# A change to a kernel

A Trainium2 kernel in raw Bass. Each change is traced through the code before it is run; then its result is given, and at the end why.

## The inputs

From the reference program:

~~~python
kernel_name = 'mk_flamingo_gated_d1_seqx_r4_1efb4c'
~~~

The reference program's inputs, by name, type and shape:

~~~text
x: float32 [8, 256, 512]
ctx_512: float32 [8, 256, 128]
g_xattn: float32 [1]
g_ffn: float32 [1]
L0_xattn_q_norm_w: float32 [512]
L0_xattn_k_norm_w: float32 [128]
L0_xattn_w_out: float32 [512, 512]
L0_ffn_A: float32 [64, 16, 512]
L0_ffn_B: float32 [64, 512, 16]
L0_ffn_W: float32 [512, 512]
L0_ffn_bias: float32 [512]
~~~

## The kernel

This version passes the check below. Parts that the changes do not touch are left out, as marked.

~~~python
import numpy as np
import concourse.bass as bass
from concourse import mybir
from contextlib import ExitStack
F32 = mybir.dt.float32
F32R = mybir.dt.float32r
BF16 = mybir.dt.bfloat16
ALU = mybir.AluOpType
ACT = mybir.ActivationFunctionType
AX = mybir.AxisListType
P = 128
BATCHES, SEQ, DIM = 8, 256, 512
TILES = SEQ // P
HEADS, KV = 16, 4
HD = DIM // HEADS
GROUP = HEADS // KV
CTX = KV * HD
CHUNKS = DIM // P
ADAPTERS, RANK, TOPK = 64, 16, 4
PER_CHUNK = P // RANK
ROUTES = ADAPTERS // PER_CHUNK
EPS = 1e-5
SCALE = HD ** -0.5
NEG = -1e30
LOWEST = -3.0e38
SHIFT_ROW = 3 * HD
CONST_COLS = {}
# ... lines 28 to 32 left out
N_CONST = _at
N_KEPT = CONST_COLS["mask"][1]
BANKS = 6
def _unit_order():
    u = [("F", "yT", 0), ("F", "yT", 1)]
    for v in range(4):
        u += [("A", "scores", 4 * v + k) for k in range(4)] + [("F", "vecs", v)]
    u += [("A", "maxT", 0), ("F", "ssq", 0), ("F", "normT", 0)]
    u += [("A", "st", n) for n in range(4)]
    u += [("F", "maskT", 0)] + [("A", "st", n) for n in range(4, 6)]
    u += [("F", "spread", v) for v in range(4)] + [("A", "st", n) for n in range(6, 12)]
    u += [("A", "pv", 0), ("A", "pv", 1), ("N", "qkT", 0), ("N", "qkT", 1), ("N", "qkT", 2), ("F", "vsum", 0)]
    u += [("A", "pv", 2), ("A", "pv", 3), ("A", "proj", 0), ("A", "proj", 1)]
    return u
UNITS = _unit_order()
PLACE = {(kind, n): at for at, (_, kind, n) in enumerate(UNITS)}
def bank_of(kind, n):
    return PLACE[(kind, n)] % BANKS
def held_before(kind, n, here, before):
    at = PLACE[(kind, n)]
    for k in range(at - 1, -1, -1):
        if k % BANKS == at % BANKS and UNITS[k][0] in here:
            return (*UNITS[k], 0)
    for k in range(len(UNITS) - 1, -1, -1):
        if k % BANKS == at % BANKS and UNITS[k][0] in before:
            return (*UNITS[k], 1)
    return None
def build(nc, a):
    ctx = ExitStack()
    with ctx:
        def sb(name, shape, dt=F32):
            return ctx.enter_context(nc.sbuf_tensor(name, [P, *shape], dt))
        def sem(name):
            return ctx.enter_context(nc.semaphore(name))
# ... lines 67 to 80 left out
        x_next = sb("x_next", [TILES, DIM])
# ... lines 82 to 85 left out
        q_cos = sb("q_cos", [TILES, DIM])
        q_sin = sb("q_sin", [TILES, DIM])
# ... lines 88 to 99 left out
        roped = sb("roped", [TILES, DIM])
# ... lines 101 to 103 left out
        aggr = sb("aggr", [TILES, 2])
        k_stats = sb("k_stats", [TILES, 6])
        k_aggr = sb("k_aggr", [TILES, 2])
        rms = sb("rms", [2, TILES])
# ... lines 108 to 120 left out
        k_hi, k_lo = roped[:, 0, 0:SEQ], roped[:, 0, SEQ:2 * SEQ]
# ... lines 122 to 134 left out
        stage = [x_out[:, :, :].rearrange("p a b -> p (a b)"),
                 spread[:, :, :].rearrange("p a b -> p (a b)").bitcast(F32),
                 *(nc.alloc_sbuf_tensor_at(f"in_yT_{k}", [P, PIECE], F32, offset=y_arena + 4 * PIECE * k)[:, :]
                   for k in range(2)),
                 *(probs1[:, g, :, :].rearrange("p k c -> p (k c)") for g in range(1, KV))]
        banks = [ctx.enter_context(nc.psum_tensor(f"bank{k}", [P, 512], F32)) for k in range(BANKS)]
        acc = [ctx.enter_context(nc.psum_tensor(f"acc{t}", [P, 512], F32)) for t in range(TILES)]
        def bank(kind, n):
            return banks[bank_of(kind, n)]
        PER = dict(
# ... lines 145 to 154 left out
        ONCE = ("const_loaded", "trig_loaded", "expand_loaded", "vectors_loaded", "gates_loaded", "w_hi_done",
                "w_lo_by_pool", "w_lo_by_dve", *(f"w{s}_loaded" for s in range(len(stage))), "tables", "gated", "constants", "expand_ready", "fills", "exponents")
        S = {k: sem(k) for k in (*PER, *ONCE)}
        def wait(eng, name, batch, done=None):
            eng.wait_ge(S[name], PER[name] * batch + (PER[name] if done is None else done))
        def settled_wait(eng, name, batch, done=None):
            value = PER[name] * batch + (PER[name] if done is None else done)
            if not isinstance(batch, int):
                value = eng.compute_val(value)
                eng.wait_ge(S[name], 1)
            eng.wait_ge(S[name], value)
        def split_lo(eng, c):
            s = c % len(stage)
            eng.wait_ge(S["w_hi_done"], c + 1)
            ins = eng.tensor_tensor(w_part(w_lo, c), stage[s], w_part(w_hi, c).bitcast(F32), ALU.subtract)
            if c == X_OUT_LAST:
                ins.then_inc(S["x_out_free"], 32)
            else:
                ins.then_inc(S["w_lo_by_pool" if c in LO_BY_POOL else "w_lo_by_dve"], 1)
        def wait_split(eng, c):
            if c == X_OUT_LAST:
                eng.wait_ge(S["x_out_free"], 32)
            elif c in LO_BY_POOL:
                eng.wait_ge(S["w_lo_by_pool"], LO_BY_POOL.index(c) + 1)
            else:
                eng.wait_ge(S["w_lo_by_dve"], LO_BY_DVE.index(c) + 1)
        def wait_all_split(eng):
            eng.wait_ge(S["x_out_free"], 32)
            eng.wait_ge(S["w_lo_by_pool"], len(LO_BY_POOL) - 1)
            eng.wait_ge(S["w_lo_by_dve"], len(LO_BY_DVE))
        READ = {"yT": lambda n: ("yT_lo_ready", n + 1), "scores": lambda n: ("maxed", 2 * n + 2),
                "vecs": lambda n: ("vecs_ready", n + 1), "ssq": lambda n: ("ssqT_ready", 1),
# ... lines 187 to 192 left out
        AHEAD = {"A": 0, "F": -1, "N": 1}
        def tile_of(u):
            return (u, 0, 0) if u < KV else ((u - KV) // 2, 1 - (u - KV) % 2, 1)
        def chain(eng, name, batch):
            count = [0]
            def did(ins, last=False):
                count[0] += 1
                assert count[0] <= PER[name]
                ins.then_inc(S[name], 1)
            def settle():
                wait(eng, name, batch, count[0])
            return did, settle
        def halves(ap, s):
            return ap.rearrange("p (g n s d) -> p g n s d", g=KV, s=2, d=HD // 2)[:, :, :, s, :]
        def run(eng, step):
            step(-1, "NX", "")
            step(0, "ANX", "N")
            with eng.Fori(1, BATCHES - 2) as i:
                step(i, "FANX", "AN")
            step(BATCHES - 2, "FAN", "FAN")
            step(BATCHES - 1, "FA", "FAN")
            step(BATCHES, "F", "FA")
        block = ctx.enter_context(nc.Block())
        @block.sync
        def _(sp):
            def load_values(b):
                sp.dma_start(values[:, :, :], a["ctx"][b].rearrange("(t p) c -> p t c", p=P)
                             ).then_inc(S["values_loaded"], 16)
            def load_res(b):
                sp.dma_start(x_res[:, :, :], a["x"][b].rearrange("(t p) c -> p t c", p=P)
                             ).then_inc(S["res_loaded"], 16)
            def step(i, here, before):
# ... lines 225 to 247 left out
                if "N" in here:
                    wait(sp, "qk_lo_ready", i + 1)
                    for g in range(KV):
                        rows = slice(g * HD, (g + 1) * HD)
# ... lines 252 to 264 left out
        def _(pe):
            def step(i, here, before):
                def take(kind, n, implied=None):
                    held = held_before(kind, n, here, before)
                    if held:
                        stage_, k, m, ago = held
                        name, count = READ[k](m)
                        if name != implied:
                            wait(pe, name, i + AHEAD[stage_] - ago, count)
                    return bank(kind, n)
                def products(out, terms, name, first=True, last=True):
                    for k, (l, r) in enumerate(terms):
                        ins = nc.tensor.matmul(out, l, r, start=(first and k == 0),
                                               stop=(last and k == len(terms) - 1), skip_group_check=True)
                    if name:
                        ins.then_inc(S[name], 1)
                f, n = i - 1, i + 1
                def y_transposed(t):
                    wait(pe, "y_ready", f, t + 1)
                    ps = take("yT", t)
                    for c in range(CHUNKS):
                        ins = nc.tensor.transpose(ps[:, c * P:(c + 1) * P], scratch[:, t, c * P:(c + 1) * P], ident)
                    ins.then_inc(S["yT_done"], 1)
                def scores(u):
                    if u in (0, 2, 4, 6):
                        wait(pe, f"stacked{u // 2}", i)
                    ps = take("scores", u)
                    t = u // (HEADS // 2)
                    for k in range(2):
                        h = 2 * (u % (HEADS // 2)) + k
                        ins = nc.tensor.matmul(ps[:, k * SEQ:(k + 1) * SEQ],
                                               q_stack[0:SHIFT_ROW, h, t * P:(t + 1) * P],
                                               k_stack[0:SHIFT_ROW, h // GROUP, :], start=True, stop=True)
                    ins.then_inc(S["scores_done"], 1)
                def adapter_vecs(v):
# ... lines 300 to 302 left out
                    for k in range(2):
# ... lines 304 to 307 left out
                        products(out, terms[:2 * CHUNKS], None, last=False)
                        if v == 0 and k == 0:
                            wait(pe, "yT_lo_ready", f)
                        products(out, terms[2 * CHUNKS:], "vecs_done" if k else None, first=False)
                def squared_norms():
                    wait(pe, "squared", f)
                    ps = take("ssq", 0)
                    for parity in range(2):
                        for q in range(4):
                            ins = nc.tensor.matmul(ps[q * HD:(q + 1) * HD, 0:SEQ],
                                                   pick[:, parity * HD:(parity + 1) * HD],
                                                   squares[:, 2 * q + parity, :], start=(parity == 0),
                                                   stop=(parity == 1), skip_group_check=True)
                    ins.then_inc(S["ssq_done"], 1)
                def norms_transposed():
                    wait(pe, "ssqT_ready", f)
                    ps = take("normT", 0)
                    for t in range(TILES):
                        ins = nc.tensor.transpose(ps[:, t * P:(t + 1) * P], ssqT[:, t * P:(t + 1) * P], ident)
                    ins.then_inc(S["normT_done"], 1)
                def maxima_transposed():
                    wait(pe, "maxed", i)
                    ps = take("maxT", 0)
                    nc.tensor.transpose(ps[0:TILES * HEADS, 0:P], maxima[:, :], ident).then_inc(S["maxT_done"], 1)
                def base(t, start, end):
                    toks = slice(t * P, (t + 1) * P)
                    terms = [(y[:, c, toks], w[:, c, :]) for y, w in
                             ((yT_hi, w_hi["w"]), (yT_lo, w_hi["w"]), (yT_hi, w_lo["w"])) for c in range(CHUNKS)]
                    products(acc[t][:, :], terms[start:end], None, first=(start == 0), last=False)
                def scores_T(u):
                    if u == 0:
                        wait(pe, "shift_stacked", i)
                    ps = take("st", u)
                    g, kb, t = tile_of(u)
                    nc.tensor.matmul(ps[:, :], k_stack[0:SHIFT_ROW + 1, g, kb * P:(kb + 1) * P],
                                     q_stack[0:SHIFT_ROW + 1, g * GROUP:(g + 1) * GROUP, t * P:(t + 1) * P],
                                     start=True, stop=True).then_inc(S["st_done"], 1)
                def mask_transposed():
                    wait(pe, "routed", f)
                    ps = take("maskT", 0)[:, :].bitcast(BF16)
                    for t in range(TILES):
                        ins = nc.tensor.transpose(ps[:, t * P:(t + 1) * P], chosen[:, t, :], ident_bf[:, :])
                    ins.then_inc(S["maskT_done"], 1)
                def mask_spread(v):
                    if v == 0:
                        wait(pe, "chosenT_ready", f)
                    ps = take("spread", v)
                    for k in range(2):
                        ins = nc.tensor.matmul(ps[:, k * SEQ:(k + 1) * SEQ], expand[:, 2 * v + k, :], chosenT[:, :],
                                               start=True, stop=True)
                    ins.then_inc(S["spread_done"], 1)
                def attend(u):
                    t, with_values = u // 2, u % 2
                    if u == 0:
                        wait(pe, "values_loaded", i)
                    if not with_values:
                        wait(pe, "masked", i, 4 * (t + 1))
                        wait(pe, "exp_done", i, (4, 12)[t])
                    ps = take("pv", u)
                    for kb in range(t + 1):
                        for g in range(KV):
                            pr = probs1[:, g, kb, :] if t else probs0[:, g, :]
                            l = values[:, kb, g * HD:(g + 1) * HD] if with_values else ones[:, :]
                            ins = nc.tensor.matmul(ps[g * HD:(g + 1) * HD, :], l, pr, start=(kb == 0),
                                                   stop=(kb == t), skip_group_check=True)
                    ins.then_inc(S["pv_done"], 1)
                def chosen_sum():
                    wait(pe, "vsum_ready", f)
                    ps = take("vsum", 0)
                    nc.tensor.matmul(ps[:, 0:SEQ], spread_sum, ssqT[:, :], start=True, stop=True
                                     ).then_inc(S["vsum_done"], 1)
                def qk_transposed(u):
                    if u < TILES:
                        wait(pe, "q_roped", n, u + 1)
                    else:
                        wait(pe, "k_roped", n)
                    ps = take("qkT", u)
                    for c in range(CHUNKS if u < TILES else TILES):
                        src = roped[:, u, c * P:(c + 1) * P] if u < TILES else k_rope[:, c, :]
                        ins = nc.tensor.transpose(ps[:, c * P:(c + 1) * P], src, ident)
                    ins.then_inc(S["qkT_done"], 1)
                def project(t):
                    wait(pe, "o_hi_ready", i, t + 1)
                    ps = take("proj", t)
                    terms = [(o[:, t, c * P:(c + 1) * P], w[:, c, :]) for o, w in
                             ((o_hi, w_hi["o"]), (o_hi, w_lo["o"]), (o_lo, w_hi["o"])) for c in range(CHUNKS)]
                    products(ps[:, :], terms[:2 * CHUNKS], None, last=False)
                    wait(pe, "o_lo_ready", i, t + 1)
                    products(ps[:, :], terms[2 * CHUNKS:], "proj_done", first=False)
                def delta(t):
                    toks = slice(t * P, (t + 1) * P)
                    for k in range(2):
                        if t == 0:
                            wait(pe, "u_hi_ready", f, k + 1)
                        products(acc[t][:, :], [(u_hi[:, j, toks], w[:, j, :]) for w in (w_hi["b"], w_lo["b"])
                                                for j in range(4 * k, 4 * k + 4)], None, first=False, last=False)
                    if t == 0:
                        wait(pe, "u_lo_ready", f)
                    products(acc[t][:, :], [(u_lo[:, j, toks], w_hi["b"][:, j, :]) for j in range(ROUTES)],
                             "acc_done", first=False)
                if here == "NX":
                    pe.wait_ge(S["const_loaded"], 16)
                    pe.wait_ge(S["constants"], 1)
                    pe.wait_ge(S["fills"], 5)
                F, A, N = "F" in here, "A" in here, "N" in here
                if F:
                    y_transposed(0)
                    y_transposed(1)
                for v in range(4):
                    if A:
                        for k in range(4):
                            scores(4 * v + k)
                    if F:
                        adapter_vecs(v)
                if F:
                    base(0, 0, 4)
                if A:
                    maxima_transposed()
                if F:
                    squared_norms()
                    base(0, 4, 12)
                    norms_transposed()
                if A:
                    for u in range(4):
                        scores_T(u)
                if F:
                    base(1, 0, 4)
                    mask_transposed()
                if A:
                    for u in range(4, 6):
                        scores_T(u)
                if F:
                    for v in range(4):
                        mask_spread(v)
                    base(1, 4, 12)
                if A:
                    for u in range(6, 12):
                        scores_T(u)
                    attend(0)
                    attend(1)
                if N:
                    for u in range(3):
                        qk_transposed(u)
                if F:
                    chosen_sum()
                if A:
                    attend(2)
                    attend(3)
                if here == "ANX":
                    wait_all_split(pe)
                    pe.wait_ge(S["expand_ready"], 1)
                if A:
                    project(0)
                    project(1)
                if F:
                    delta(0)
# ... lines 464 to 466 left out
        def _(act):
            def load_x(n):
                nc.scalar.dma_start(x_next[:, :, :], a["x"][n].rearrange("(t p) c -> p t c", p=P)
                                    ).then_inc(S["x_loaded"], 16)
                nc.scalar.dma_start(ctx_next[:, :, :], a["ctx"][n].rearrange("(t p) c -> p t c", p=P)
                                    ).then_inc(S["ctx_loaded"], 16)
            def load_weights(c):
                s = c % len(stage)
                if c >= len(stage):
                    wait_split(act, c - len(stage))
                nc.scalar.dma_start(stage[s], a["weights"][c]).then_inc(S[f"w{s}_loaded"], 16)
            def split_hi(c):
                act.wait_ge(S[f"w{c % len(stage)}_loaded"], 16 * (c // len(stage) + 1))
                nc.scalar.copy(w_part(w_hi, c), stage[c % len(stage)]).then_inc(S["w_hi_done"], 1)
            def step(i, here, before):
                f, n = i - 1, i + 1
                def exponentials(u):
                    g, kb, t = tile_of(u)
                    to = probs1[:, g, kb, :] if t else probs0[:, g, :]
                    wait(act, "st_done", i, u + 1)
                    nc.scalar.activation(to, bank("st", u)[:, :], ACT.Exp).then_inc(S["exp_done"], 1)
                def quotient_hi(t):
                    wait(act, "quotient_ready", i, t + 1)
                    nc.scalar.copy(o_hi[:, t, :], scratch[:, 1, :]).then_inc(S["o_hi_ready"], 1)
                if here == "NX":
                    load_x(0)
                    act.wait_ge(S["const_loaded"], 16)
                    for c in range(len(stage)):
                        load_weights(c)
                    for c in range(3):
                        split_hi(c)
                if here == "ANX":
                    act.wait_ge(S["expand_loaded"], 16)
                    nc.scalar.copy(expand[:, :, :].rearrange("p j c -> p (j c)"), expand_f
                                   ).then_inc(S["expand_ready"], 1)
                    act.wait_ge(S["gates_loaded"], 48)
                    nc.scalar.activation(gates[:, :], gates[:, :], ACT.Tanh).then_inc(S["gated"], 1)
                    for c in range(3, len(W_PIECES)):
                        if len(stage) <= c + 4 < len(W_PIECES):
                            load_weights(c + 4)
                        split_hi(c)
                if "F" in here:
                    for t in range(TILES):
                        wait(act, "yT_done", f, t + 1)
                        nc.scalar.copy(yT_hi[:, :, t * P:(t + 1) * P],
                                       bank("yT", t)[:, :].rearrange("p (c q) -> p c q", c=CHUNKS)
                                       ).then_inc(S["yT_hi_ready"], 1)
                    for v in range(4):
                        ps = bank("vecs", v)[:, :].rearrange("p (k t) -> p k t", k=2)
                        wait(act, "vecs_done", f, v + 1)
                        nc.scalar.activation(squares[:, 2 * v:2 * v + 2, :], ps, ACT.Square).then_inc(S["squared"], 1)
                        if v == 0 and "A" in here:
                            for g in range(KV):
                                wait(act, f"stacked{g}", i)
                        nc.scalar.copy(vecs[:, 2 * v:2 * v + 2, :], ps).then_inc(S["vecs_ready"], 1)
                if "A" in here:
                    wait(act, "maxT_done", i)
                    nc.scalar.mul(minus_max[0:TILES * HEADS, :].bitcast(F32R), bank("maxT", 0)[0:TILES * HEADS, 0:P],
                                  -1.0).then_inc(S["minus_ready"], 1)
                if "F" in here:
                    wait(act, "ssq_done", f)
                    nc.scalar.copy(ssqT[:, :], bank("ssq", 0)[:, 0:SEQ]).then_inc(S["ssqT_ready"], 1)
                if "A" in here:
                    for u in range(4):
                        exponentials(u)
                if "F" in here:
                    wait(act, "maskT_done", f)
                    nc.scalar.copy(chosenT[:, :], bank("maskT", 0)[:, :].bitcast(BF16)[:, 0:SEQ]
                                   ).then_inc(S["chosenT_ready"], 1)
                if here == "ANX":
                    wait_all_split(act)
                if "A" in here:
                    for u in range(4, 6):
                        exponentials(u)
                if "F" in here:
                    for v in range(4):
                        wait(act, "spread_done", f, v + 1)
                        nc.scalar.copy(spread[:, 2 * v:2 * v + 2, :],
                                       bank("spread", v)[:, :].rearrange("p (k t) -> p k t", k=2)
                                       ).then_inc(S["spread_ready"], 1)
                if "A" in here:
                    for u in range(6, 12):
                        exponentials(u)
                if "N" in here:
                    for t in range(TILES):
                        wait(act, "qkT_done", n, t + 1)
                        if t == 0 and "F" in here:
                            wait(act, "vsum_ready", f)
                        nc.scalar.copy(q_hi[:, :, t * P:(t + 1) * P].bitcast(F32R),
                                       bank("qkT", t)[:, :].rearrange("p (c q) -> p c q", c=CHUNKS)
                                       ).then_inc(S["qk_hi_ready"], 1)
                    wait(act, "qkT_done", n)
                    nc.scalar.copy(k_hi.bitcast(F32R), bank("qkT", 2)[:, 0:SEQ]).then_inc(S["qk_hi_ready"], 1)
                if "F" in here:
                    wait(act, "vsum_done", f)
                    nc.scalar.copy(v_hi[:, :], bank("vsum", 0)[:, 0:SEQ]).then_inc(S["v_hi_ready"], 1)
                if "A" in here:
                    quotient_hi(0)
                if "X" in here:
                    wait(act, "k_roped", n)
                    load_x(n + 1)
                if "A" in here:
                    quotient_hi(1)
            run(act, step)
        @block.vector
        def _(dve):
            def tables():
                cos, sin = (trig[:, k * TILES * HD:(k + 1) * TILES * HD] for k in range(2))
                todo = []
                for heads, w, to_cos, to_sin in ((HEADS, qw_b, q_cos, q_sin), (KV, kw_b, k_cos, k_sin)):
                    hd = HD // 2
                    for t in range(TILES):
                        at = lambda ap, s: ap.rearrange("p (h s d) -> p h s d", h=heads, s=2)[:, :, s, :]
                        wide = lambda ap, s: ap[:, t * HD + s * hd:t * HD + (s + 1) * hd].unsqueeze(1).broadcast_to(
                            [P, heads, hd])
                        for s in range(2):
                            todo.append((at(to_cos[:, t, :], s), at(w, s), wide(cos, s)))
                            todo.append((at(to_sin[:, t, :], s), at(w, 1 - s), wide(sin, s)))
                for out, l, r in todo:
                    dve.tensor_tensor(out, l, r, ALU.mult).then_inc(S["tables"], 1)
                return len(todo)
            def statistics(n):
                did, settle = chain(dve, "stat_step", n)
                wait(dve, "x_loaded", n)
                for t in range(TILES):
                    did(dve.bn_stats(stats[:, t, :], x_next[:, t, :]))
                wait(dve, "ctx_loaded", n)
                for t in range(TILES):
                    did(dve.bn_stats(k_stats[:, t, :], ctx_next[:, t, :]))
                settled_wait(dve, "stat_step", n, 4)
                for t in range(TILES):
                    did(dve.bn_aggr(aggr[:, t, :], stats[:, t, :]))
                    did(dve.bn_aggr(k_aggr[:, t, :], k_stats[:, t, :]))
                settle()
                did(dve.tensor_scalar(rms[:, 0, :], aggr[:, :, 1], HD * (1.0 + EPS), HD * EPS * EPS,
                                      ALU.mult, ALU.add))
                did(dve.tensor_tensor(rms[:, 1, :], k_aggr[:, :, 0], k_aggr[:, :, 0], ALU.mult))
                settle()
                dve.scalar_tensor_tensor(out=rms[:, 1, :], in0=k_aggr[:, :, 1], scalar=EPS, in1=rms[:, 1, :],
                                         op0=ALU.add, op1=ALU.add).then_inc(S["rms_ready"], 1)
            normed, product = scratch[:, 0, :], scratch[:, 1, :]
            def rotate_queries(n, t):
                out = roped[:, t, :].rearrange("p (n g d) -> p g n d", n=GROUP, g=KV)
                heads = lambda ap: ap.rearrange("p (g n d) -> p g n d", g=KV, n=GROUP)
                if t == 0:
                    wait(dve, "rooted", n)
                dve.tensor_scalar(normed, x_next[:, t, :], aggr[:, t, 0:1], rms[:, 0, t:t + 1],
                                  ALU.subtract, ALU.mult).then_inc(S["q_step"], 1)
                wait(dve, "q_step", n, 4 * t + 1)
                dve.tensor_tensor(out, heads(normed), heads(q_cos[:, t, :]), ALU.mult).then_inc(S["q_step"], 1)
                for s in range(2):
                    dve.tensor_tensor(halves(product, s), halves(normed, 1 - s), halves(q_sin[:, t, :], s),
                                      ALU.mult).then_inc(S["q_step"], 1)
                wait(dve, "q_step", n, 4 * t + 4)
                dve.tensor_tensor(out, out, heads(product), ALU.add).then_inc(S["q_roped"], 1)
            def rotate_keys(n):
                did, settle = chain(dve, "k_step", n)
                for t in range(TILES):
                    did(dve.tensor_scalar(k_norm[:, t, :], ctx_next[:, t, :], rms[:, 1, t:t + 1], None, ALU.mult))
                settle()
                flat = lambda ap: ap[:, :, :].rearrange("p t c -> p (t c)")
                swap = lambda ap, s: ap.rearrange("p (h s d) -> p h s d", s=2, d=HD // 2)[:, :, s, :]
                did(dve.tensor_tensor(flat(k_rope), flat(k_norm), flat(k_cos), ALU.mult))
                wait(dve, "q_roped", n)
                for s in range(2):
                    did(dve.tensor_tensor(swap(product[:, 0:TILES * CTX], s), swap(flat(k_norm), 1 - s),
                                          swap(flat(k_sin), s), ALU.mult))
                settle()
                dve.tensor_tensor(flat(k_rope), flat(k_rope), product[:, 0:TILES * CTX], ALU.add
                                  ).then_inc(S["k_roped"], 1)
            def maxima_of(b, units):
                for u in units:
                    t, ps = u // (HEADS // 2), bank("scores", u)
                    settled_wait(dve, "scores_done", b, u + 1)
                    if u >= 4:
                        settled_wait(dve, "maxed", b, 2 * u - 6)
                    for k in range(2):
                        h, keys = 2 * (u % (HEADS // 2)) + k, (t + 1) * P
                        slot = probs0[:, u % 4, k * SEQ:k * SEQ + keys]
                        dve.tensor_tensor_reduce(slot, ps[:, k * SEQ:k * SEQ + keys],
                                                 mask[:, 2 * P - keys:2 * P], 1.0, LOWEST, ALU.add, ALU.max,
                                                 maxima[:, t * HEADS + h:t * HEADS + h + 1]).then_inc(S["maxed"], 1)
            def route(f):
                did, settle = chain(dve, "route_step", f)
                wait(dve, "normT_done", f)
                dve.tensor_copy(norms[:, :, 0:ADAPTERS].rearrange("p t (q a) -> p t q a", q=4),
                                bank("normT", 0)[:, 0:TILES * P].rearrange("p (t q a) -> p t q a", t=TILES, q=4
                                                                          )[:, :, :, 0:RANK]
                                ).then_inc(S["norms_taken"], 1)
                settled_wait(dve, "norms_taken", f)
                for t in range(TILES):
                    did(dve.max(top[:, t, :], norms[:, t, 0:ADAPTERS]))
                settle()
                did(dve.tensor_copy(wanted[:, :, 0:TOPK], top[:, :, 0:TOPK]))
                settled_wait(dve, "route_step", f, 3)
                for t in range(TILES):
                    did(dve.match_replace(replaced[:, t, :], wanted[:, t, :], norms[:, t, :], -2.0))
                settle()
                dve.tensor_scalar(chosen[:, :, :].rearrange("p t (q a) -> p t q a", q=4)[:, :, :, 0:RANK],
                                  replaced[:, :, 0:ADAPTERS].rearrange("p t (q a) -> p t q a", q=4),
                                  -1.5, None, ALU.is_lt).then_inc(S["routed"], 1)
            def choose(f):
                for v in range(4):
                    wait(dve, "spread_ready", f, v + 1)
                    if v == 0:
                        wait(dve, "vecs_ready", f)
                    part = vecs[:, 2 * v:2 * v + 2, :]
                    dve.tensor_tensor(part, part, spread[:, 2 * v:2 * v + 2, :], ALU.mult).then_inc(S["picked"], 1)
                wait(dve, "picked", f)
                dve.tensor_reduce(ssqT[:, :], vecs[:, :, :].rearrange("p j t -> p t j"), AX.X, ALU.add
                                  ).then_inc(S["vsum_ready"], 1)
            sums = scratch[:, 0, :]
            def inverse_sums(b, t):
                wait(dve, "pv_done", b, 2 * t + 1)
                dve.transpose(sums, bank("pv", 2 * t)[:, :]).then_inc(S["sums_taken"], 1)
                wait(dve, "sums_taken", b, t + 1)
                dve.reciprocal(inverse[:, :], sums.rearrange("p (k r) -> p k r", r=HD)[:, :, 0]
                               ).then_inc(S["norm_step"], 1)
                wait(dve, "norm_step", b, 2 * t + 1)
                dve.transpose(sums, inverse[:, :].unsqueeze(2).broadcast_to([P, DIM // HD, HD])
                              ).then_inc(S["norm_step"], 1)
            def quotient(b, t):
                wait(dve, "norm_step", b, 2 * t + 2)
                wait(dve, "pv_done", b, 2 * t + 2)
                if t:
                    wait(dve, "o_hi_ready", b, t)
                dve.tensor_tensor(scratch[:, 1, :], bank("pv", 2 * t + 1)[:, :], sums, ALU.mult
                                  ).then_inc(S["quotient_ready"], 1)
            def quotient_lo(b, t):
                wait(dve, "o_hi_ready", b, t + 1)
                dve.tensor_tensor(o_lo[:, t, :], scratch[:, 1, :], o_hi[:, t, :].bitcast(F32), ALU.subtract
                                  ).then_inc(S["o_lo_ready"], 1)
            def v_low(f):
                wait(dve, "v_hi_ready", f)
                dve.tensor_tensor(v_lo[:, :], bank("vsum", 0)[:, 0:SEQ], v_hi[:, :].bitcast(F32), ALU.subtract
                                  ).then_inc(S["v_lo_ready"], 1)
            def spread_v(f, b):
                if b is not None:
                    wait(dve, "pv_done", b)
                for k in range(2):
                    js = slice(4 * k, 4 * k + 4)
                    dve.tensor_tensor(u_hi[:, js, :], spread[:, js, :],
                                      v_hi[:, :].bitcast(F32).unsqueeze(1).broadcast_to([P, 4, SEQ]), ALU.mult
                                      ).then_inc(S["u_hi_ready"], 1)
            def low_queries(n, t):
                cols = slice(t * P, (t + 1) * P)
                wait(dve, "qk_hi_ready", n, t + 1)
                dve.tensor_tensor(q_lo[:, :, cols].bitcast(F32R),
                                  bank("qkT", t)[:, :].rearrange("p (c q) -> p c q", c=CHUNKS),
                                  q_hi[:, :, cols], ALU.subtract).then_inc(S["qk_lo_ready"], 1)
            def residual(b):
                did, settle = chain(dve, "y_step", b)
                for t in range(TILES):
                    wait(dve, "proj_done", b, t + 1)
                    if t == 0:
                        wait(dve, "res_loaded", b)
                    dve.scalar_tensor_tensor(out=x_res[:, t, :], in0=bank("proj", t)[:, :], scalar=gates[:, 0:1],
                                             in1=x_res[:, t, :], op0=ALU.mult, op1=ALU.add
                                             ).then_inc(S["x1_ready"], 1)
                    wait(dve, "x1_ready", b, t + 1)
                    did(dve.bn_stats(r_stats[:, t, :], x_res[:, t, :]))
                    settled_wait(dve, "y_step", b, 2 * t + 1)
                    did(dve.bn_aggr(r_aggr[:, t, :], r_stats[:, t, :]))
                    settle()
                    dve.tensor_scalar(r_rms[:, t:t + 1], r_aggr[:, t, 1:2], EPS, None, ALU.add
                                      ).then_inc(S["var_ready"], 1)
                    wait(dve, "y_rooted", b, t + 1)
                    dve.tensor_scalar(scratch[:, t, :], x_res[:, t, :], r_aggr[:, t, 0:1], r_rms[:, t:t + 1],
                                      ALU.subtract, ALU.mult).then_inc(S["y_ready"], 1)
            def result(f):
                wait(dve, "biased", f)
                for t in range(TILES):
                    wait(dve, "acc_done", f, t + 1)
                    dve.scalar_tensor_tensor(out=x_out[:, t, :], in0=acc[t][:, :], scalar=gates[:, 1:2],
                                             in1=x_out[:, t, :], op0=ALU.mult, op1=ALU.add
                                             ).then_inc(S["out_ready"], 1)
            def step(i, here, before):
                f, n = i - 1, i + 1
                if here == "NX":
                    dve.memset(ones[:, :], 1.0).then_inc(S["fills"], 1)
                    dve.memset(k_stack[SHIFT_ROW:SHIFT_ROW + 1, :, :].bitcast(F32), 1.0).then_inc(S["fills"], 1)
# ... lines 748 to 750 left out
                    dve.wait_ge(S["fills"], 5)
                    statistics(n)
                    dve.wait_ge(S["trig_loaded"], 16)
                    dve.wait_ge(S["vectors_loaded"], 32)
                    dve.wait_ge(S["tables"], tables())
                    dve.wait_ge(S["const_loaded"], 16)
                    dve.tensor_copy(ident_bf[:, :], ident).then_inc(S["constants"], 1)
                if "F" in here:
                    for t in range(TILES):
                        wait(dve, "yT_hi_ready", f, t + 1)
                        cols = slice(t * P, (t + 1) * P)
                        dve.tensor_tensor(yT_lo[:, :, cols],
                                          bank("yT", t)[:, :].rearrange("p (c q) -> p c q", c=CHUNKS),
                                          yT_hi[:, :, cols].bitcast(F32), ALU.subtract
                                          ).then_inc(S["yT_lo_ready"], 1)
                if "A" in here:
                    maxima_of(i, range(0, 8))
                if "N" in here and "F" in here:
                    rotate_queries(n, 0)
                if "A" in here:
                    maxima_of(i, range(8, HEADS))
                if "N" in here and "F" not in here:
                    rotate_queries(n, 0)
                if "N" in here:
                    rotate_queries(n, 1)
                    rotate_keys(n)
                if "F" in here:
                    route(f)
                    choose(f)
                if "A" in here:
                    inverse_sums(i, 0)
                    quotient(i, 0)
                if "N" in here:
                    low_queries(n, 0)
                if "A" in here:
                    quotient_lo(i, 0)
                    inverse_sums(i, 1)
                if "N" in here:
                    low_queries(n, 1)
                    wait(dve, "qk_hi_ready", n)
                    dve.tensor_tensor(k_lo.bitcast(F32R), bank("qkT", 2)[:, 0:SEQ], k_hi, ALU.subtract
                                      ).then_inc(S["qk_lo_ready"], 1)
                if "A" in here:
                    quotient(i, 1)
                if "F" in here:
                    v_low(f)
                if "A" in here:
                    quotient_lo(i, 1)
                if "F" in here:
                    spread_v(f, i if "A" in here else None)
                if here == "NX":
                    dve.wait_ge(S["gated"], 1)
                    dve.tensor_scalar(gated_bias[:, :], gated_bias[:, :], gates[:, 1:2], None, ALU.mult
                                      ).then_inc(S["gated"], 1)
                if "A" in here:
                    residual(i)
                if "X" in here:
                    statistics(n + 1)
                if here == "NX":
                    for c in LO_BY_DVE:
                        split_lo(dve, c)
                if "F" in here:
                    result(f)
            run(dve, step)
        @block.gpsimd
        def _(pool):
            def step(i, here, before):
                f, n = i - 1, i + 1
                def root(batch):
                    wait(pool, "rms_ready", batch)
                    flat = rms[:, :, :].rearrange("p a t -> p (a t)")
                    pool.tensor_tensor(flat, flat, minus_half[:, :], ALU.pow).then_inc(S["rooted"], 1)
                if here == "NX":
                    pool.memset(minus_half[:, :], -0.5).then_inc(S["exponents"], 1)
                    pool.wait_ge(S["exponents"], 1)
                if here == "NX":
                    root(0)
                    for c in LO_BY_POOL:
                        split_lo(pool, c)
                    root(1)
                if "F" in here:
# ... lines 832 to 834 left out
                    pool.tensor_tensor(x_out[:, :, :], x_res[:, :, :],
                                       gated_bias[:, :].unsqueeze(1).broadcast_to([P, TILES, DIM]), ALU.add
                                       ).then_inc(S["biased"], 1)
                if "A" in here:
                    for u in range(8):
                        t, g = u // KV, u % KV
                        block_ = (probs1[:, g, 1, :] if t else probs0[:, g, :]).rearrange("p (n q) -> p n q", n=GROUP)
                        settled_wait(pool, "exp_done", i, 5 + 2 * g if t else g + 1)
                        pool.affine_select(out=block_, in_=block_, compare_op=ALU.is_ge, fill=0.0, base=0,
                                           pattern=[[0, GROUP], [1, P]], channel_multiplier=-1
                                           ).then_inc(S["masked"], 1)
                if "F" in here:
# ... lines 847 to 849 left out
                    for k in range(2):
                        js = slice(4 * k, 4 * k + 4)
                        pool.tensor_tensor(u_lo[:, js, :], spread[:, js, :],
                                           v_lo[:, :].bitcast(F32).unsqueeze(1).broadcast_to([P, 4, SEQ]), ALU.mult
                                           ).then_inc(S["u_lo_ready"], 1)
                if "A" in here:
                    for t in range(TILES):
                        wait(pool, "var_ready", i, t + 1)
                        pool.tensor_tensor(r_rms[:, t:t + 1], r_rms[:, t:t + 1], minus_half[:, 0:1], ALU.pow
                                           ).then_inc(S["y_rooted"], 1)
                if "X" in here and here != "NX":
                    root(n + 1)
            run(pool, step)
W_PIECES = [("o", 0), ("o", 1), ("a", 0), ("a", 1), ("a", 2), ("a", 3), ("w", 0), ("w", 1),
            ("b", 0), ("b", 1), ("b", 2), ("b", 3)]
PIECE = 1024
LO_BY_POOL, LO_BY_DVE, X_OUT_LAST = (0, 1, 2, 3, 4, 7), (5, 6, 8, 9, 10, 11), 7
def w_part(w, c):
    name, k = W_PIECES[c]
    return w[name][:, :, :].rearrange("p a b -> p (a b)")[:, k * PIECE:(k + 1) * PIECE]
def constants():
    t = np.zeros((P, N_CONST), np.float32)
    def put(name, value):
        t[:, slice(*CONST_COLS[name])] = np.asarray(value, np.float32).reshape(P, -1)
    r = np.arange(P)
    put("ident", np.eye(P))
    put("spread_sum", (r[:, None] % RANK == r[None, :] % RANK) / TOPK ** 2)
    col = np.arange(HD)
    put("pick", np.stack([col[None, :] == parity * PER_CHUNK + r[:, None] // RANK for parity in range(2)], 1))
    k = np.arange(P)
    diagonal = np.where(k[None, :] <= r[:, None], 0.0, NEG)
    put("mask", np.concatenate([np.zeros((P, P)), diagonal], 1))
# ... lines 882 to 889 left out
    put("expand", r[:, None, None] == row[None, :, None] + r[None, None, :] // RANK)
    return t
def kernel(**inputs):
    import concourse.bacc as bacc
    from concourse.bass_utils import run_bass_kernel_spmd
    w_out, A, B, W = (np.asarray(inputs[k]) for k in ("L0_xattn_w_out", "L0_ffn_A", "L0_ffn_B", "L0_ffn_W"))
# ... lines 896 to 898 left out
    bt = B.transpose(0, 2, 1).reshape(ROUTES, P, DIM).transpose(1, 0, 2).reshape(P, -1)
    pieces = np.concatenate([o, at, wt, bt], 1).reshape(P, len(W_PIECES), PIECE).transpose(1, 0, 2)
    given = {
        "x": inputs["x"], "ctx": inputs["ctx_512"], "weights": pieces, "const": constants(),
# ... lines 903 to 909 left out
    for name, value in given.items():
        value = np.ascontiguousarray(value)
        arrays[f"in_{name}"] = value
        a[name] = nc.dram_tensor(f"in_{name}", value.shape, mybir.dt.from_np(value.dtype), kind="ExternalInput").ap()
    a["out"] = nc.dram_tensor("out_0", (BATCHES, SEQ, DIM), F32, kind="ExternalOutput").ap()
# ... lines 915 to 918 left out
~~~

## The check

Each version is built for the chip and then run in the instruction-level simulator with its race detector on. The run must end, and the outputs must be finite and agree with the reference within bounds. A version can fail by a data race, a semaphore race, a deadlock, NaN or inf, wrong values, a read of memory that it has not written, or a refusal by the build. The simulator fills memory that was never written with NaN and refuses most reads of bytes that still belong to an earlier tile. The race detector takes semaphore waits and drains, with what follows from them, as order. Queue order serves between TensorE's matmuls and transposes, except in the row-tile case below; on another engine it does not order a compute instruction's write after an earlier compute instruction's read, whatever the distance. It also counts as data races, when nothing orders them, two engines on one PSUM bank and 32-partition quadrant, reads included; two matmuls from different row tiles of one tiling mode into one bank and quadrant; and two Pool instructions in which different Q7 cores both read or both write the same 16 partitions, the cores being counted from each operand's start partition. A wait on an engine's compute instruction covers its earlier compute instructions. Most reads of SBUF or PSUM bytes last written under another tensor's name are refused, padding included.

## Change 1, to the kernel above

~~~diff
--- before.py
+++ after.py
@@ -330,6 +330,8 @@
                     ps = take("maxT", 0)
                     nc.tensor.transpose(ps[0:TILES * HEADS, 0:P], maxima[:, :], ident).then_inc(S["maxT_done"], 1)
                 def base(t, start, end):
+                    if start == end:
+                        return
                     toks = slice(t * P, (t + 1) * P)
                     terms = [(y[:, c, toks], w[:, c, :]) for y, w in
                              ((yT_hi, w_hi["w"]), (yT_lo, w_hi["w"]), (yT_hi, w_lo["w"])) for c in range(CHUNKS)]
@@ -427,25 +429,31 @@
                     squared_norms()
                     base(0, 4, 12)
                     norms_transposed()
+                    base(1, 0, 3)
                 if A:
                     for u in range(4):
                         scores_T(u)
                 if F:
-                    base(1, 0, 4)
+                    base(1, 3, 5)
                     mask_transposed()
                 if A:
                     for u in range(4, 6):
                         scores_T(u)
                 if F:
+                    base(1, 5, 9 if A else 5)
                     for v in range(4):
                         mask_spread(v)
-                    base(1, 4, 12)
+                    base(1, 9 if A else 5, 12)
                 if A:
                     for u in range(6, 12):
                         scores_T(u)
+                if N and not F:
+                    for u in range(3):
+                        qk_transposed(u)
+                if A:
                     attend(0)
                     attend(1)
-                if N:
+                if N and F:
                     for u in range(3):
                         qk_transposed(u)
                 if F:
@@ -502,6 +510,8 @@
                     act.wait_ge(S["gates_loaded"], 48)
                     nc.scalar.activation(gates[:, :], gates[:, :], ACT.Tanh).then_inc(S["gated"], 1)
                     for c in range(3, len(W_PIECES)):
+                        if c == 3:
+                            wait(act, "stacked1", i)
                         if len(stage) <= c + 4 < len(W_PIECES):
                             load_weights(c + 4)
                         split_hi(c)
@@ -534,7 +544,9 @@
                     nc.scalar.copy(chosenT[:, :], bank("maskT", 0)[:, :].bitcast(BF16)[:, 0:SEQ]
                                    ).then_inc(S["chosenT_ready"], 1)
                 if here == "ANX":
-                    wait_all_split(act)
+                    for c in range(len(W_PIECES)):
+                        if c % len(stage) >= 4:
+                            wait_split(act, c)
                 if "A" in here:
                     for u in range(4, 6):
                         exponentials(u)
@@ -605,20 +617,22 @@
                 dve.scalar_tensor_tensor(out=rms[:, 1, :], in0=k_aggr[:, :, 1], scalar=EPS, in1=rms[:, 1, :],
                                          op0=ALU.add, op1=ALU.add).then_inc(S["rms_ready"], 1)
             normed, product = scratch[:, 0, :], scratch[:, 1, :]
-            def rotate_queries(n, t):
+            def rotate_queries(n, t, part):
                 out = roped[:, t, :].rearrange("p (n g d) -> p g n d", n=GROUP, g=KV)
                 heads = lambda ap: ap.rearrange("p (g n d) -> p g n d", g=KV, n=GROUP)
-                if t == 0:
-                    wait(dve, "rooted", n)
-                dve.tensor_scalar(normed, x_next[:, t, :], aggr[:, t, 0:1], rms[:, 0, t:t + 1],
-                                  ALU.subtract, ALU.mult).then_inc(S["q_step"], 1)
-                wait(dve, "q_step", n, 4 * t + 1)
-                dve.tensor_tensor(out, heads(normed), heads(q_cos[:, t, :]), ALU.mult).then_inc(S["q_step"], 1)
-                for s in range(2):
-                    dve.tensor_tensor(halves(product, s), halves(normed, 1 - s), halves(q_sin[:, t, :], s),
-                                      ALU.mult).then_inc(S["q_step"], 1)
-                wait(dve, "q_step", n, 4 * t + 4)
-                dve.tensor_tensor(out, out, heads(product), ALU.add).then_inc(S["q_roped"], 1)
+                if part == 0:
+                    if t == 0:
+                        wait(dve, "rooted", n)
+                    dve.tensor_scalar(normed, x_next[:, t, :], aggr[:, t, 0:1], rms[:, 0, t:t + 1],
+                                      ALU.subtract, ALU.mult).then_inc(S["q_step"], 1)
+                    wait(dve, "q_step", n, 4 * t + 1)
+                    for s in range(2):
+                        dve.tensor_tensor(halves(product, s), halves(normed, 1 - s), halves(q_sin[:, t, :], s),
+                                          ALU.mult).then_inc(S["q_step"], 1)
+                else:
+                    dve.tensor_tensor(out, heads(normed), heads(q_cos[:, t, :]), ALU.mult).then_inc(S["q_step"], 1)
+                    wait(dve, "q_step", n, 4 * t + 4)
+                    dve.tensor_tensor(out, out, heads(product), ALU.add).then_inc(S["q_roped"], 1)
             def rotate_keys(n):
                 did, settle = chain(dve, "k_step", n)
                 for t in range(TILES):
@@ -714,6 +728,10 @@
                 dve.tensor_tensor(q_lo[:, :, cols].bitcast(F32R),
                                   bank("qkT", t)[:, :].rearrange("p (c q) -> p c q", c=CHUNKS),
                                   q_hi[:, :, cols], ALU.subtract).then_inc(S["qk_lo_ready"], 1)
+            def low_keys(n):
+                wait(dve, "qk_hi_ready", n)
+                dve.tensor_tensor(k_lo.bitcast(F32R), bank("qkT", 2)[:, 0:SEQ], k_hi, ALU.subtract
+                                  ).then_inc(S["qk_lo_ready"], 1)
             def residual(b):
                 did, settle = chain(dve, "y_step", b)
                 for t in range(TILES):
@@ -763,33 +781,47 @@
                                           bank("yT", t)[:, :].rearrange("p (c q) -> p c q", c=CHUNKS),
                                           yT_hi[:, :, cols].bitcast(F32), ALU.subtract
                                           ).then_inc(S["yT_lo_ready"], 1)
-                if "A" in here:
-                    maxima_of(i, range(0, 8))
-                if "N" in here and "F" in here:
-                    rotate_queries(n, 0)
-                if "A" in here:
+                if here == "ANX":
+                    split_lo(dve, 5)
+                    split_lo(dve, 6)
+                if "A" in here:
+                    maxima_of(i, range(0, 4))
+                    if "N" in here and "F" in here:
+                        rotate_queries(n, 0, 0)
+                    maxima_of(i, range(4, 8))
+                    if "N" in here and "F" in here:
+                        rotate_queries(n, 0, 1)
                     maxima_of(i, range(8, HEADS))
-                if "N" in here and "F" not in here:
-                    rotate_queries(n, 0)
+                if here == "ANX":
+                    split_lo(dve, 11)
                 if "N" in here:
-                    rotate_queries(n, 1)
+                    if "F" not in here:
+                        rotate_queries(n, 0, 0)
+                        rotate_queries(n, 0, 1)
+                    rotate_queries(n, 1, 0)
+                    rotate_queries(n, 1, 1)
                     rotate_keys(n)
+                if here == "ANX":
+                    for c in (8, 9, 10):
+                        split_lo(dve, c)
                 if "F" in here:
                     route(f)
                     choose(f)
+                if "N" in here and "F" not in here:
+                    low_queries(n, 0)
+                    low_queries(n, 1)
+                    low_keys(n)
                 if "A" in here:
                     inverse_sums(i, 0)
                     quotient(i, 0)
-                if "N" in here:
+                if "N" in here and "F" in here:
                     low_queries(n, 0)
                 if "A" in here:
                     quotient_lo(i, 0)
                     inverse_sums(i, 1)
-                if "N" in here:
+                if "N" in here and "F" in here:
                     low_queries(n, 1)
-                    wait(dve, "qk_hi_ready", n)
-                    dve.tensor_tensor(k_lo.bitcast(F32R), bank("qkT", 2)[:, 0:SEQ], k_hi, ALU.subtract
-                                      ).then_inc(S["qk_lo_ready"], 1)
+                    low_keys(n)
                 if "A" in here:
                     quotient(i, 1)
                 if "F" in here:
@@ -806,9 +838,6 @@
                     residual(i)
                 if "X" in here:
                     statistics(n + 1)
-                if here == "NX":
-                    for c in LO_BY_DVE:
-                        split_lo(dve, c)
                 if "F" in here:
                     result(f)
             run(dve, step)
@@ -863,7 +892,7 @@
 W_PIECES = [("o", 0), ("o", 1), ("a", 0), ("a", 1), ("a", 2), ("a", 3), ("w", 0), ("w", 1),
             ("b", 0), ("b", 1), ("b", 2), ("b", 3)]
 PIECE = 1024
-LO_BY_POOL, LO_BY_DVE, X_OUT_LAST = (0, 1, 2, 3, 4, 7), (5, 6, 8, 9, 10, 11), 7
+LO_BY_POOL, LO_BY_DVE, X_OUT_LAST = (0, 1, 2, 3, 4, 7), (5, 6, 11, 8, 9, 10), 7
 def w_part(w, c):
     name, k = W_PIECES[c]
     return w[name][:, :, :].rearrange("p a b -> p (a b)")[:, k * PIECE:(k + 1) * PIECE]
~~~

### Trace

1. Hunks in the diff's order.
- `base`: returns at once when `start == end`.
- PE step: `acc[1]` terms are cut as 0-3, 3-5, 5-9, 9-12 (without A: 0-3, 3-5, none, 5-12). In ANX and NX, `qk_transposed` moves before `attend(0)`.
- ACT, ANX: a wait on `stacked1` at `c == 3`.
- ACT, ANX: `wait_all_split(act)` becomes `wait_split` for `c % len(stage) >= 4`.
- `rotate_queries`: split into parts 0 and 1, with the cosine product moved behind the two sine products (`scratch`, `roped`, `q_step`).
- `low_keys`: factored out.
- DVE step: the splits move from NX to ANX, part 0 moves between maxima groups, and the low parts move earlier where F is absent.
- The NX split loop is removed.
- `LO_BY_DVE` becomes (5, 6, 11, 8, 9, 10).

2. Terms of `acc[1]`. With A, 3+2+4+3 = 12; without A, 3+2+0+7 = 12. `first=(start == 0)` holds only for the first call, so one start matmul clears the bank. The Trainium skill's PSUM page says that clear covers the bank it writes, and `acc[1]` is a bank of its own, so interleaved groups elsewhere are untouched. An empty call would have done nothing anyway, since `products` gets no name.

3. Does the earlier `base(1, 0, 3)` overwrite `acc[1]` before `result(f-1)` read it? DVE runs `result` at the end of step i-1 and the yT_lo subtracts at the start of step i. `adapter_vecs` contains `wait(pe, "yT_lo_ready", f)`, which PE passes before any `base`. That wait covers the earlier DVE instructions. The yT_lo operands are ready by the same line.

4. Banks under the moved `qk_transposed`. Positions: yT 0-1, five per v over 2-21, maxT 22, ssq 23, normT 24, st0-3 25-28, maskT 29, st4-5 30-31, spread 32-35, st6-11 36-41, pv0-1 42-43, qkT 44-46, vsum 47, pv2-3 48-49, proj 50-51. Modulo 6: pv0 bank 0, pv1 bank 1, qkT banks 2, 3, 4, pv2 bank 0, pv3 bank 1, proj banks 2, 3. qkT follows st8, st9, st10 in its banks and pv0/pv1 follow st6/st7, so the swap changes no order within a bank. proj0 still takes bank 2 after qkT0's reader. The table behind `READ` for qkT is left out, but the change does not touch it.

5. Number of stages: x_out, spread, two in_yT, and probs1 for g = 1, 2, 3, which is 7. NX loads c = 0..6. In ANX, c = 3 loads 7, c = 4 loads 8, up to c = 7 loading 11. The `wait_split` values there are for 0..4, all Pool pieces.

6. The reduced ACT wait. `c % 7 >= 4` gives 4, 5, 6, 11. Piece 4 waits `w_lo_by_pool` >= 5; 5, 6 and 11 wait `w_lo_by_dve` >= 1, 2, 3. DVE issues 5, 6, 11, 8, 9, 10, which agrees with the new tuple. Those stages are probs1 g1 (4 and 11), g2 (5) and g3 (6). Exponentials 0-3 write probs0; 4-5 write probs1 g0; 6 onward write g1 to g3, behind the waits.

7. Do the dropped pieces leave a race on spread (1, 8) or in_yT (2, 9, 3, 10)? ACT next writes yT_hi in step 1 after `yT_done`, and spread after `spread_done`. Both come from PE instructions issued after `wait_all_split(pe)` in ANX. x_out is written by Pool, whose gating lines 832 to 834 are unchanged. The order is carried through PE.

8. Can the new `stacked1` wait block? The tanh that feeds `gated` comes before it, so DVE's `dve.wait_ge(S["gated"], 1)` in NX is met. `stacked1` for batch 0 comes from SP after `qk_lo_ready`, which DVE raises in NX through `low_queries(0, ...)` and `low_keys(0)`, before its gated wait. Nothing printed in that path needs a weight piece past 2. The next increments of `stacked1` follow ACT's own q_hi of batch 1, later than this wait, so they cannot meet it.

9. Deadlock in ANX. DVE first waits `w_hi_done` 6 and 7. ACT reaches c = 5 and 6 needing only Pool splits 0..3, and Pool needs `w_hi_done` 1..4. Pool then does 4 and 7 (`w_hi_done` 5 and 8) and `root(1)`, whose `rms_ready` comes from `statistics(1)` in DVE's NX. DVE's maxima need scores, for which PE waits on the stacks and on the earlier readers of their banks, none of them a later maximum. Split 11 needs `w_hi_done` 12; ACT's loop waits on no DVE split, so it gets there. ACT then passes maxT, exponentials 0-3, the four splits, and exponentials 4-11. DVE rotates the queries and keys, then does 8, 9, 10.

10. DVE now waits on `qk_hi_ready` before `inverse_sums`. ACT writes q_hi after exponential 11 and `qkT_done`; PE issues the transposes after st11 and before `attend`, needing `q_roped`, `k_roped` and exps. None of these needs a pv reader, so no cycle appears. Had PE kept the old order, attend would merely come first. PE's `wait_all_split` before `project` needs splits issued before `inverse_sums`, and holds.

11. `q_step` in the split rotation: tensor_scalar is 4t+1, the sine products are 4t+2 and 4t+3, cosine is 4t+4. The wait at 4t+1 precedes every read of `normed`; `wait(dve, "q_step", n, 4 * t + 4)` follows the cosine and covers `out` and `product` before the add. For t = 1, the wait at 5 covers the earlier add's read of `product`.

12. Part 0 now runs after maxima 0-3 and writes both halves of scratch, which PE transposed for yT. DVE waited `yT_hi_ready` for both t at the top of the step; ACT raised it after `yT_done`. `roped` row 0, holding k_hi and k_lo, is written only in part 1, after `scores_done` 8 and so after stacked0..3. `rooted` for n comes from Pool's end of the previous step, reachable without this step's DVE.

13. Early `low_queries` and `low_keys` in ANX. q_lo's old readers, the stack DMAs of batch 0, ended before the scores DVE waited for. `k_lo` overwrites roped only after `qk_hi_ready` n in full, hence after all transposes. Whether q_lo shares bytes with another buffer stands in left-out lines; ACT's guards around vecs suggest a neighbour used only where F is present.

14. Maxima groups 0-3, 4-7, 8-15 keep the `maxed` waits by u, so probs0 slots are reused under the same values. All operands stay in memories their engines may reach.

15. Weighing: no printed line yields a fault. The riskiest new access is the exponentials into probs1 g1 over stage 4 with fewer waits; `wait_split(act, c)` for 4 and 11 closes it, with the PE wait closing spread and in_yT. What remains is unseen aliasing and SP lines. The forecast is a pass.

Verdict before the run: it passes the check (chance of passing: 83 in 100).

### Result

The version passed the check.

## Why change 1 passed

A near version failed with a data race:

~~~text
RaceCondition: Single-core race (core 0)
WRITE(roped) without proper synchronization with prior op READ(roped) that updates stacked2 to 160, but this WRITE only waited on stacked2 >= 96. The prior op is SDMA packets on HWDGE queue of SP (qSPDynamicHW) engines 0,1,2,3,4,5,6,7,8,9,10,11,12,13,14,15 (#51 on engine 0).
Prior Instruction I-112 :  SP DMACopy out=[dt.float32@k_stack_set+33280:[[1024, 32], [1, 256]]] in=[dt.float32@roped_set+65536:[[1024, 32], [1, 256]]] queue=qSPDynamicHW mode=Copy oob_is_err=True cce_op=AluOpType.bypass single_packet=False ant_dge_precooked=False  update:S[stacked2]+=16
[cut]
~~~

From that version to this one:

~~~diff
--- before.py
+++ after.py
@@ -627,9 +627,9 @@
                                       ALU.subtract, ALU.mult).then_inc(S["q_step"], 1)
                     wait(dve, "q_step", n, 4 * t + 1)
-                    dve.tensor_tensor(out, heads(normed), heads(q_cos[:, t, :]), ALU.mult).then_inc(S["q_step"], 1)
-                else:
                     for s in range(2):
                         dve.tensor_tensor(halves(product, s), halves(normed, 1 - s), halves(q_sin[:, t, :], s),
                                           ALU.mult).then_inc(S["q_step"], 1)
+                else:
+                    dve.tensor_tensor(out, heads(normed), heads(q_cos[:, t, :]), ALU.mult).then_inc(S["q_step"], 1)
                     wait(dve, "q_step", n, 4 * t + 4)
                     dve.tensor_tensor(out, out, heads(product), ALU.add).then_inc(S["q_roped"], 1)
~~~

The easiest place to break was `rotate_queries`, whose part 0 now runs after only `maxima_of(i, range(0, 4))`. `roped` row 0 also holds the high and low keys: `k_hi, k_lo = roped[:, 0, 0:SEQ], roped[:, 0, SEQ:2 * SEQ]`, and SP's DMAs copy from them into `k_stack`, raising `stacked0` to `stacked3`. A write to `roped[:, 0, :]` must follow those reads.

In this version part 0 writes only `normed` and `product`, both in `scratch`. The first write to `roped`, the `q_cos` product, stands in part 1, after `maxima_of(i, range(4, 8))`. That waits `scores_done` up to 8; PE's `scores(u)` waits `stacked{u // 2}` for u = 0, 2, 4, 6, so the copies counted by all four semaphores are complete by then.

The near version had the `q_cos` product in part 0. There DVE had waited only for scores 0 to 3, which imply `stacked0` and `stacked1` of the current batch. The message shows exactly this: the `roped` write had seen `stacked2 >= 96` while the DMA reading `roped` raises it to 160. The message as printed names only the reader as an instruction, but the `q_cos` product is the only write to `roped` that the two versions place differently. The rule, that a write must be ordered behind a DMA's read, comes from the message; the Trainium skill's DMA page adds that only the semaphore's full count shows a DMA to be done.

The trace in hindsight. The forecast was right. Step 12 decided it: "`roped` row 0, holding k_hi and k_lo, is written only in part 1, after `scores_done` 8 and so after stacked0..3." That is the exact line the near version breaks.

Step 8 holds in "The next increments of `stacked1` follow ACT's own q_hi of batch 1, later than this wait": SP's printed gate `wait(sp, "qk_lo_ready", i + 1)` is raised by DVE after that q_hi, so the order claimed follows through DVE.

Steps 4, 7, 8 and 13 leaned on left-out lines: the rest of `READ`, Pool's lines 832 to 834, SP's step and q_lo's placement. The pass settles those doubts for the simulator only; on a chip, not run. Step 15 ranked the probs1 stages riskiest, though the near fault lay in `roped`.

To carry over. When part of a helper moves ahead of a wait, list each buffer that part writes, aliases included, and check that the waits still ahead of it cover every DMA reading those bytes.
